# A change to a kernel

A Trainium2 kernel in Tile for eight cores. Each change is traced through the code before it is run; then its result is given, and at the end why.

## The inputs

From the reference program:

~~~python
kernel_name = 'mk_perceiver_d1_seqx_r2_71a59c'
~~~

The reference program's inputs, by name, type and shape, before any split over the cores:

~~~text
x: bfloat16 [16, 64, 1024]
ctx_2048: bfloat16 [16, 1601, 1024]
L0_xattn_conv_w: bfloat16 [64, 64]
L0_xattn_conv_b: bfloat16 [64]
L0_xattn_bn_gamma: bfloat16 [64]
L0_xattn_bn_beta: bfloat16 [64]
L0_attn_Wq: bfloat16 [1024, 1024]
L0_attn_Wk: bfloat16 [1024, 1024]
L0_attn_Wv: bfloat16 [1024, 1024]
L0_attn_Wo: bfloat16 [1024, 1024]
L0_attn_lambda_q1: bfloat16 [64]
L0_attn_lambda_k1: bfloat16 [64]
L0_attn_lambda_q2: bfloat16 [64]
L0_attn_lambda_k2: bfloat16 [64]
L0_attn_g: bfloat16 [128]
L0_ffn_W1: bfloat16 [4096, 1024]
L0_ffn_b1: bfloat16 [4096]
L0_ffn_W2: bfloat16 [1024, 4096]
L0_ffn_b2: bfloat16 [1024]
~~~

## The kernel

This version passes the check below.

~~~python
import math
from concourse import mybir
from concourse.bass import MemoryType
from concourse.masks import make_identity
from concourse.replica_groups import get_cc_xor_peer_info
BF = mybir.dt.bfloat16
F32 = mybir.dt.float32
I16 = mybir.dt.int16
ALU = mybir.AluOpType
AF = mybir.ActivationFunctionType
AX = mybir.AxisListType
ALL = ("core_a", "core_b", "hbm")
GROUPS = [list(range(8))]
LAMBDA_INIT = 0.8 - 0.6 * math.exp(-0.3 * 12)
M = 1601
CHUNKS = [((12, 0, 1), 0, 321), ((2, 3, 4, 5), 384, 512), ((6, 7, 8, 9), 896, 512), ((10, 11), 1408, 256)]
CH = {mt: ci for ci, (ts, _, _) in enumerate(CHUNKS) for mt in ts}
ECOL = {mt: m0 + sum(65 if u == 12 else 128 for u in ts[:ts.index(mt)]) for ts, m0, _ in CHUNKS for mt in ts}
RND = 192.0
def input_shard_spec():
    return {
        "x": (ALL, None, None),
        "ctx_2048": (ALL, None, None),
        "L0_ffn_W1": (ALL, None),
        "L0_ffn_b1": (ALL,),
        "L0_ffn_W2": (None, ALL),
    }
def kernel(tc, ins, outs):
    nc = tc.nc
    x = ins["x"].rearrange("b c n -> (b c) n")
    ctx = ins["ctx_2048"]
    out = outs[0].rearrange("b c n -> (b c) n")
    V, A, G, T = nc.vector, nc.scalar, nc.gpsimd, nc.tensor
    EN = mybir.EngineType
    order = tc.manual_schedule(engines={EN.PE, EN.DVE, EN.Activation, EN.SP})
    order.__enter__()
    def ap3(t, k):
        return t[:].rearrange("p (a b) -> p a b", a=k)
    pers = tc.alloc_tile_pool(name="pers", bufs=1)
    psum = tc.alloc_tile_pool(name="psum", bufs=1, space=MemoryType.PSUM)
    def mm(name):
        return psum.tile([128, 512], F32, name=name, tag="mm", bufs=5)
    def tp(name):
        return psum.tile([128, 8, 128], BF, name=name, tag="tp", bufs=3)
    def P(shape, dt, name):
        return pers.tile(shape, dt, name=name)
    x_bf = P([128, 1024], BF, "x_bf")
    x1 = P([128, 1024], F32, "x1")
    x1b = P([128, 1024], BF, "x1b")
    x1T = P([128, 8, 128], BF, "x1T")
    xx1 = P([128, 1024], F32, "xx1")
    x1c = x1
    tt = x1
    x2 = P([128, 1024], F32, "x2")
    xnb = x1b
    wq = P([128, 8, 1024], BF, "wq")
    wk = P([128, 8, 1024], BF, "wk")
    wv = P([128, 8, 1024], BF, "wv")
    w1T = P([128, 8, 512], BF, "w1T")
    w2T = P([128, 4, 1024], BF, "w2T")
    idn = P([128, 128], BF, "idn")
    idf = P([128, 128], F32, "idf")
    onesf = P([128, 128], F32, "onesf")
    comb = P([128, 128], F32, "comb")
    maskb = P([128, 8, 64], BF, "maskb")
    nhalf = P([128, 8], F32, "nhalf")
    wc = P([128, 130], BF, "wc")
    wcn = P([128, 128], BF, "wcn")
    smb = P([128, 4], BF, "smb")
    smf = P([128, 4], F32, "smf")
    cb, gam, bet = smf[:, 0:1], smf[:, 1:2], smf[:, 2:3]
    gab = P([128, 1], BF, "gab")
    lq = P([128, 4, 64], F32, "lq")
    b1 = P([128, 4], F32, "b1")
    b2 = P([128, 1024], BF, "b2")
    abd = P([128, 8, 128], BF, "abd")
    s_i = [0]
    def sc(n=1):
        a = s_i[0]
        s_i[0] += 1
        return P([128, n], F32, f"sc{a}")
    wpool = tc.alloc_tile_pool(name="wpool", bufs=1)
    ctxp = tc.alloc_tile_pool(name="ctxp", bufs=1)
    G.memset(wcn[:], 0.0)
    nc.sync.dma_start(out=x_bf[:], in_=x)
    cx = [ctxp.tile([128, 13, 1024], BF, name=f"cx{b}") for b in range(2)]
    wn = [wpool.tile([128, 4096], BF, name=f"wn{j}") for j in range(2)]
    def load_ctx(b, t0, t1):
        nc.sync.dma_start(out=cx[b][:, t0:t1, :], in_=ctx[b, t0 * 128:t1 * 128, :].rearrange("(t p) n -> p t n", p=128))
    for b in range(2):
        nc.sync.dma_start(out=cx[b][0:65, 12, :], in_=ctx[b, 1536:1601, :])
    for t0 in range(0, 12, 2):
        for b in range(2):
            load_ctx(b, t0, t0 + 2)
    for h in range(2):
        r = slice(64 * h, 64 * h + 64)
        nc.sync.dma_start(out=wcn[r, r], in_=ins["L0_xattn_conv_w"][:, :])
    for h in range(2):
        nc.sync.dma_start(out=wn[0][:, h * 2048:(h + 1) * 2048].rearrange("p (t n) -> p t n", t=2), in_=ins["L0_ffn_W1"][h * 256:(h + 1) * 256, :].rearrange("(t p) n -> p t n", p=128))
    for h in range(2):
        r = slice(64 * h, 64 * h + 64)
        for i, n in enumerate(("L0_xattn_conv_b", "L0_xattn_bn_gamma", "L0_xattn_bn_beta")):
            nc.sync.dma_start(out=smb[r, i:i + 1], in_=ins[n][:].unsqueeze(1))
    for h in range(2):
        nc.sync.dma_start(out=wn[1][:, h * 2048:(h + 1) * 2048].rearrange("p (t n) -> p t n", t=4), in_=ins["L0_ffn_W2"][h * 512:(h + 1) * 512, :].rearrange("(t p) n -> p t n", p=128))
    def load_w(t, name, h0=0, h1=4):
        for h in range(h0, h1):
            nc.sync.dma_start(out=t[:, 2 * h:2 * h + 2, :], in_=ins[name][h * 256:(h + 1) * 256, :].rearrange("(t p) n -> p t n", p=128))
    load_w(wq, "L0_attn_Wq")
    nc.sync.dma_start(out=gab[:], in_=ins["L0_attn_g"][:].unsqueeze(1))
    lqb = P([128, 4, 64], BF, "lqb")
    b1b = P([128, 4], BF, "b1b")
    for i, n in enumerate(["q1", "k1", "q2", "k2"]):
        nc.sync.dma_start(out=lqb[:, i, :], in_=ins["L0_attn_lambda_" + n][:].partition_broadcast(128))
    nc.sync.dma_start(out=b1b[:], in_=ins["L0_ffn_b1"][:].rearrange("(t p) -> p t", p=128))
    nc.sync.dma_start(out=b2[:], in_=ins["L0_ffn_b2"][:].partition_broadcast(128))
    load_w(wk, "L0_attn_Wk", 0, 2)
    bw = P([128, 4], F32, "bw")
    wmt = P([128, 512], BF, "wmt")
    V.memset(wmt[:], 0.0)
    def warm(n):
        pd = mm("warm")
        for i in range(n):
            T.matmul(pd[:], lhsT=wmt[:, 0:128], rhs=wmt[:], start=True, stop=True)
    warm(9)
    make_identity(nc, idn[:])
    G.memset(nhalf[:], -0.5)
    G.memset(bw[:], 0.0)
    def rstd_of(var, eps, n=1):
        ve, r = sc(n), sc(n)
        V.tensor_scalar(out=ve[:], in0=var, scalar1=eps, scalar2=None, op0=ALU.add)
        G.tensor_tensor(out=r[:], in0=ve[:], in1=nhalf[:, 0:n], op=ALU.pow)
        return r
    def stats(src):
        st, mv = P([128, 12], F32, f"st{s_i[0]}"), sc(2)
        for h in range(2):
            V.bn_stats(out=st[:, 6 * h:6 * h + 6], in_=src[:, 512 * h:512 * h + 512])
        V.bn_aggr(out=mv[:], in_=st[:])
        return mv
    def norm_T(dst, nb, src, mv, rs):
        nmr = sc()
        V.scalar_tensor_tensor(out=nmr[:], in0=mv[:, 0:1], scalar=-1.0, in1=rs[:], op0=ALU.mult, op1=ALU.mult)
        A.activation(out=nb[:, 512:1024], in_=src[:, 512:1024], func=AF.Identity, bias=nmr[:], scale=rs[:])
        V.tensor_scalar(out=nb[:, 0:512], in0=src[:, 0:512], scalar1=mv[:, 0:1], scalar2=rs[:], op0=ALU.subtract, op1=ALU.mult)
        yield
        for h in range(2):
            pt = tp("ptx")
            for k in range(4):
                T.transpose(pt[:, k, :], nb[:, h * 512 + k * 128:h * 512 + (k + 1) * 128], idn[:])
            (A.copy if h else V.tensor_copy)(out=dst[:, 4 * h:4 * h + 4, :], in_=pt[:, 0:4, :])
        yield
    mv = stats(x_bf)
    rs = rstd_of(mv[:, 1:2], 1e-5)
    ln1 = norm_T(x1T, x1b, x_bf, mv, rs)
    next(ln1)
    E = ctxp.tile([128, 1664], BF, name="E")
    nmx = P([128, 4], F32, "nmx")
    rsum = P([128, 4], F32, "rsum")
    cT = {}
    def energies(ci):
        _, m0, w = CHUNKS[ci]
        en = mm("en")
        for k in range(8):
            if k == 5:
                yield
            for b in range(2):
                T.matmul(en[b * 64:b * 64 + 64, 0:w], lhsT=x1T[:, k, b * 64:b * 64 + 64], rhs=cT[ci, b][:, k, 0:w], start=k == 0, stop=k == 7)
        V.tensor_reduce(out=nmx[:, ci:ci + 1], in_=en[:, 0:w], axis=AX.X, op=ALU.max, negate=True)
        A.activation(out=E[:, m0:m0 + w], in_=en[:, 0:w], func=AF.Exp, bias=nmx[:, ci:ci + 1], accum_out=rsum[:, ci:ci + 1])
        yield
    def background(s):
        if s == 1:
            next(ln1)
        if s == 3:
            G.tensor_scalar(out=x1[:], in0=x_bf[:], scalar1=mv[:, 0:1], scalar2=rs[:], op0=ALU.subtract, op1=ALU.mult)
            G.tensor_tensor(out=xx1[:], in0=x_bf[:], in1=x1[:], op=ALU.add)
            G.memset(maskb[:], 0.0)
            G.affine_select(out=maskb[0:64], in_=maskb[0:64], compare_op=ALU.is_ge, fill=-1e30, base=0, pattern=[[0, 8], [-1, 64]], channel_multiplier=1)
            G.affine_select(out=maskb[64:128], in_=maskb[64:128], compare_op=ALU.is_ge, fill=-1e30, base=0, pattern=[[0, 8], [-1, 64]], channel_multiplier=1)
            G.memset(onesf[:], 1.0)
            G.memset(abd[:], 0.0)
            G.memset(wc[:, 128:130], 0.0)
            G.memset(wc[0:64, 128:129], 1.0)
            G.memset(wc[64:128, 129:130], 1.0)
        if s == 6:
            G.tensor_copy(out=idf[:], in_=idn[:])
            G.tensor_tensor(out=comb[:, 0:64], in0=idf[:, 0:64], in1=idf[:, 64:128], op=ALU.add)
            G.tensor_scalar(out=comb[:, 64:128], in0=comb[:, 0:64], scalar1=1.0 / 16, scalar2=None, op0=ALU.mult)
            G.tensor_copy(out=comb[:, 0:64], in_=comb[:, 64:128])
    lp = P([128, 2, 64], F32, "lp")
    ls, le, lam, gsc = sc(2), sc(2), sc(), sc()
    steps = [(12, 0), (12, 1)] + [(mt, b) for t0 in range(0, 12, 2) for b in range(2) for mt in (t0, t0 + 1)]
    due = {}
    for s, (mt, b) in enumerate(steps):
        ci = CH[mt]
        e0 = ECOL[mt] - CHUNKS[ci][1]
        if (ci, b) not in cT:
            cT[ci, b] = wpool.tile([128, 8, 512], BF, name=f"cT{b}", bufs=2)
        ms = min(128, M - mt * 128)
        pt = psum.tile([128, 8, 128], BF, name="ptc", tag="mm", bufs=5) if s % 3 == 2 else tp("ptc")
        for k in range(8):
            T.transpose(pt[:, k, 0:ms], cx[b][0:ms, mt, k * 128:(k + 1) * 128], idn[0:ms, 0:ms])
        dst = cT[ci, b][:, :, e0:e0 + ms]
        if s == 24 or s < 24 and s % 5 in (1, 3):
            A.copy(out=dst, in_=pt[:, :, 0:ms])
        else:
            V.tensor_copy(out=dst, in_=pt[:, :, 0:ms])
        background(s)
        if all(st in steps[:s + 1] for st in steps if CH[st[0]] == ci):
            due[s + 2] = ci
        if s in due:
            e = energies(due.pop(s))
            next(e)
            if s == 23:
                late_e = e
            else:
                next(e)
    assert len(steps) == 26 and list(due.values()) == [3]
    next(late_e)
    for _ in energies(3):
        pass
    pw = tp("pw")
    T.transpose(pw[:, 0, :], wcn[:], idn[:])
    V.tensor_copy(out=wc[:, 0:128], in_=pw[:, 0, :])
    warm(9)
    nm, f, tot, rt = sc(), sc(4), sc(), sc()
    V.tensor_reduce(out=nm[:], in_=nmx[:], axis=AX.X, op=ALU.min)
    A.activation(out=f[:], in_=nmx[:], func=AF.Exp, bias=nm[:], scale=-1.0)
    ft, fr = sc(4), sc(4)
    V.tensor_tensor_reduce(out=ft[:], in0=f[:], in1=rsum[:], scale=1.0, scalar=0.0, op0=ALU.mult, op1=ALU.add, accum_out=tot[:])
    V.reciprocal(out=rt[:], in_=tot[:])
    V.tensor_scalar(out=fr[:], in0=f[:], scalar1=rt[:], scalar2=None, op0=ALU.mult)
    wcs = P([128, 4, 130], BF, "wcs")
    for ci in range(4):
        if ci % 2:
            A.activation(out=wcs[:, ci, :], in_=wc[:], func=AF.Copy, scale=fr[:, ci:ci + 1])
        else:
            V.tensor_scalar(out=wcs[:, ci, :], in0=wc[:], scalar1=fr[:, ci:ci + 1], scalar2=None, op0=ALU.mult)
    aT = ctxp.tile([128, 13, 2, 64], BF, name="aT")
    pas = []
    def attnT_mm(g0):
        n = 1 if g0 == 12 else 3
        pa = mm("pa")
        ms = 128 if g0 < 12 else 65
        for i in range(n):
            mt = g0 + i
            T.matmul(pa[0:ms, i * 130:i * 130 + 130], lhsT=E[:, ECOL[mt]:ECOL[mt] + ms], rhs=wcs[:, CH[mt], :], start=True, stop=True)
        pas.append((g0, n, ms, pa))
    dens = {}
    def attnT_den(g0, n, ms, pa):
        pav = pa[0:ms, 0:n * 130].rearrange("p (i c) -> p i c", c=130)
        den = dens[g0] = P([128, 3, 2], F32, f"den{g0}")
        V.tensor_scalar(out=den[0:ms, 0:n, :], in0=pav[:, :, 128:130], scalar1=1e-9, scalar2=None, op0=ALU.add)
    def attnT_norm(g0, n, ms, pa):
        pav, den = pa[0:ms, 0:n * 130].rearrange("p (i c) -> p i c", c=130), dens[g0]
        V.tensor_tensor(out=aT[0:ms, g0:g0 + n, :, :], in0=pav[:, :, 0:128].rearrange("p i (b c) -> p i b c", b=2),
                        in1=den[0:ms, 0:n, :].unsqueeze(3).to_broadcast([ms, n, 2, 64]), op=ALU.mult)
    def xr_mm(xr, c0, w, mts):
        for mt in mts:
            ms = 128 if mt < 12 else 65
            for b in range(2):
                T.matmul(xr[b * 64:b * 64 + 64, 0:w], lhsT=aT[0:ms, mt, b, :], rhs=cx[b][0:ms, mt, c0:c0 + w], start=mt == mts[0], stop=mt == mts[-1])
    bst = P([128, 18], F32, "bst")
    def t_stats(i, xr, c0, w):
        V.tensor_tensor(out=tt[:, c0:c0 + w], in0=x1c[:, c0:c0 + w], in1=xr[:, 0:w], op=ALU.subtract)
        V.bn_stats(out=bst[:, 6 * i:6 * i + 6], in_=tt[:, c0:c0 + w])
    G.tensor_copy(out=smf[:, 0:3], in_=smb[:, 0:3])
    G.tensor_scalar(out=x1c[:], in0=x1[:], scalar1=cb, scalar2=None, op0=ALU.subtract)
    for g0 in (12, 0, 3, 6, 9):
        attnT_mm(g0)
    a1 = wpool.tile([128, 4096], BF, name="a1", tag="cT0", bufs=2)
    a2 = wpool.tile([128, 4096], BF, name="a2", tag="cT0", bufs=2)
    for q in range(4):
        A.activation(out=a1[:, q * 1024:q * 1024 + 1024], in_=wn[0][:, q * 1024:q * 1024 + 1024], func=AF.Abs)
    G.tensor_tensor(out=a1[:, 0:1024].bitcast(I16), in0=a1[:, 0:1024].bitcast(I16), in1=a1[:, 1024:2048].bitcast(I16), op=ALU.max)
    def recip(g0, n, ms, pa):
        V.reciprocal(out=dens[g0][0:ms, 0:n, :], in_=dens[g0][0:ms, 0:n, :])
    for group in (pas[0:2], pas[2:4], pas[4:5]):
        for p in group:
            attnT_den(*p)
        for p in group:
            recip(*p)
        for p in group:
            attnT_norm(*p)
    MTS = [12] + list(range(12))
    xr0 = mm("xr")
    xr_mm(xr0, 0, 512, MTS)
    xr1, xr2 = mm("xr"), mm("xr")
    xr_mm(xr1, 512, 384, MTS)
    xr_mm(xr2, 896, 128, MTS)
    V.tensor_tensor(out=a1[:, 2048:3072], in0=a1[:, 2048:3072], in1=a1[:, 3072:4096], op=ALU.max)
    V.tensor_tensor(out=a1[:, 0:1024], in0=a1[:, 0:1024], in1=a1[:, 2048:3072], op=ALU.max)
    V.tensor_tensor(out=tt[:, 0:512], in0=x1c[:, 0:512], in1=xr0[:, 0:512], op=ALU.subtract)
    V.tensor_tensor(out=a1[:, 0:512], in0=a1[:, 0:512], in1=a1[:, 512:1024], op=ALU.max)
    V.bn_stats(out=bst[:, 0:6], in_=tt[:, 0:512])
    V.tensor_tensor(out=a1[:, 0:256], in0=a1[:, 0:256], in1=a1[:, 256:512], op=ALU.max)
    V.tensor_reduce(out=bw[:, 2:3], in_=a1[:, 0:256], axis=AX.X, op=ALU.max)
    t_stats(1, xr1, 512, 384)
    t_stats(2, xr2, 896, 128)
    for q in range(4):
        A.activation(out=a2[:, q * 1024:q * 1024 + 1024], in_=wn[1][:, q * 1024:q * 1024 + 1024], func=AF.Abs)
    ctxp.release()
    late = tc.alloc_tile_pool(name="late", bufs=1)
    wo = late.tile([128, 8, 1024], BF, name="wo")
    x3 = late.tile([128, 1024], F32, name="x3")
    V.bn_aggr(out=bw[:, 0:2], in_=bst[:])
    V.scalar_tensor_tensor(out=bw[:, 1:2], in0=bw[:, 0:1], scalar=bw[:, 0:1], in1=bw[:, 1:2], op0=ALU.mult, op1=ALU.add)
    def allgather(dst, src):
        with tc.collective(replica_groups=GROUPS, shared_outs=[dst], sems=1) as cc:
            (recv,) = cc.sems
            cc.remote_dma_broadcast_einops(dst, src, remote_sem=recv, repeat="R p f -> S p R f")
            cc.wait_inc(recv, 16, acquire=[dst])
    ball = P([128, 8, 4], F32, "ball")
    allgather(ball[:], bw[:])
    G.tensor_copy(out=wk[0:1, 4, 0:4], in_=ball[0:1, 0, 0:4])
    load_w(wk, "L0_attn_Wk", 2, 4)
    load_w(wo, "L0_attn_Wo")
    load_w(wv, "L0_attn_Wv")
    V.tensor_copy(out=lq[:], in_=lqb[:])
    V.tensor_copy(out=b1[:], in_=b1b[:])
    V.tensor_tensor(out=lp[:], in0=lq[:, 0:4:2, :], in1=lq[:, 1:4:2, :], op=ALU.mult)
    V.tensor_reduce(out=ls[:], in_=lp[:], axis=AX.X, op=ALU.add)
    A.activation(out=le[:], in_=ls[:], func=AF.Exp)
    V.tensor_tensor(out=lam[:], in0=le[:, 0:1], in1=le[:, 1:2], op=ALU.subtract)
    V.tensor_scalar(out=lam[:], in0=lam[:], scalar1=LAMBDA_INIT, scalar2=None, op0=ALU.add)
    V.tensor_scalar(out=gsc[:], in0=gab[:], scalar1=1.0 - LAMBDA_INIT, scalar2=None, op0=ALU.mult)
    def allmax(src):
        pm = mm("pm")
        T.transpose(pm[:, 0:128], src.to_broadcast([128, 128]), idf[:])
        r = sc()
        V.tensor_reduce(out=r[:], in_=pm[:, 0:128], axis=AX.X, op=ALU.max)
        return r
    warm(11)
    pb = mm("pb")
    T.matmul(pb[:, 0:32], lhsT=comb[:], rhs=ball[:].rearrange("p r f -> p (r f)"), start=True, stop=True)
    wgm = sc(2)
    V.tensor_reduce(out=wgm[:, 0:1], in_=ball[:, :, 2], axis=AX.X, op=ALU.max)
    bm = sc(2)
    V.tensor_reduce(out=bm[:], in_=pb[:, 0:32].rearrange("p (r f) -> p f r", f=4)[:, 0:2, :], axis=AX.X, op=ALU.add)
    bvar, bsc, bbi = sc(), sc(), sc()
    V.scalar_tensor_tensor(out=bvar[:], in0=bm[:, 0:1], scalar=bm[:, 0:1], in1=bm[:, 1:2], op0=ALU.mult, op1=ALU.subtract, reverse1=True)
    brs = rstd_of(bvar[:], 1e-5)
    dl, ndl = sc(2), sc(2)
    def delta(j):
        r = allmax(wgm[:, j:j + 1])
        V.tensor_scalar(out=dl[:, j:j + 1], in0=r[:], scalar1=0.05, scalar2=None, op0=ALU.mult)
        V.tensor_scalar(out=ndl[:, j:j + 1], in0=r[:], scalar1=-0.05, scalar2=None, op0=ALU.mult)
    delta(0)
    V.tensor_tensor(out=bsc[:], in0=brs[:], in1=gam, op=ALU.mult)
    V.scalar_tensor_tensor(out=bbi[:], in0=bm[:, 0:1], scalar=bsc[:], in1=bet, op0=ALU.mult, op1=ALU.subtract, reverse1=True)
    warm(16)
    st2, mv2 = P([128, 12], F32, "st2"), sc(2)
    h0, h1 = slice(0, 512), slice(512, 1024)
    A.activation(out=tt[:, h0], in_=tt[:, h0], func=AF.Relu, bias=bbi[:], scale=bsc[:])
    V.tensor_scalar(out=tt[:, h1], in0=tt[:, h1], scalar1=bsc[:], scalar2=bbi[:], op0=ALU.mult, op1=ALU.add)
    sx, nmean = sc(2), sc()
    V.scalar_tensor_tensor(out=x2[:, h1], in0=tt[:, h1], scalar=0.0, in1=xx1[:, h1], op0=ALU.max, op1=ALU.add, accum_out=sx[:, 1:2])
    V.scalar_tensor_tensor(out=x2[:, h0], in0=tt[:, h0], scalar=1.0, in1=xx1[:, h0], op0=ALU.mult, op1=ALU.add, accum_out=sx[:, 0:1])
    V.tensor_scalar(out=nmean[:], in0=sx[:, 0:1], scalar1=sx[:, 1:2], scalar2=-1.0 / 1024, op0=ALU.add, op1=ALU.mult)
    xnT = x1T
    A.activation(out=xnb[:, h1], in_=x2[:, h1], func=AF.Identity, bias=nmean[:])
    V.tensor_scalar(out=xnb[:, h0], in0=x2[:, h0], scalar1=nmean[:], scalar2=None, op0=ALU.add)
    for h in range(2):
        pt = tp("ptx")
        for k in range(4):
            T.transpose(pt[:, k, :], xnb[:, h * 512 + k * 128:h * 512 + (k + 1) * 128], idn[:])
        (A.copy if h else V.tensor_copy)(out=xnT[:, 4 * h:4 * h + 4, :], in_=pt[:, 0:4, :])
    V.bn_stats(out=st2[:, 0:6], in_=x2[:, h0])
    V.bn_stats(out=st2[:, 6:12], in_=x2[:, h1])
    V.bn_aggr(out=mv2[:], in_=st2[:])
    rs2 = rstd_of(mv2[:, 1:2], 1e-5)
    def rows_of(r, dst):
        dgr = late.tile([128, 128], F32, name=f"dgr{s_i[0]}")
        V.tensor_scalar(out=dgr[:], in0=idf[:], scalar1=r[:], scalar2=None, op0=ALU.mult)
        yield
        pr = tp("pr")[:].rearrange("p a b -> p (a b)").bitcast(F32)[:, 0:128]
        T.matmul(pr, lhsT=onesf[:], rhs=dgr[:], start=True, stop=True)
        A.copy(out=dst, in_=pr)
        yield
    rk, rs8 = late.tile([128, 128], F32, name="rk"), sc()
    xnS = late.tile([128, 8, 128], BF, name="xnS", tag="onb")
    tn, gq = {}, {}
    def tern(j, q, i):
        if q == 0 and i == 0:
            gq[j] = wpool.tile([128, 4096], BF, name="g1", tag="cT0", bufs=2)
            tn[j] = wpool.tile([128, 4096], BF, name=f"tn{j}", tag="cT1", bufs=2)
        qs = slice(q * 1024, q * 1024 + 1024)
        if i == 0:
            V.tensor_scalar(out=gq[j][:, qs], in0=wn[j][:, qs], scalar1=dl[:, j:j + 1], scalar2=None, op0=ALU.is_gt)
        elif i == 1:
            V.tensor_scalar(out=tn[j][:, qs], in0=wn[j][:, qs], scalar1=ndl[:, j:j + 1], scalar2=None, op0=ALU.is_lt)
        else:
            V.tensor_tensor(out=tn[j][:, qs], in0=gq[j][:, qs], in1=tn[j][:, qs], op=ALU.subtract)
    def ternary(j, q):
        for i in range(3):
            tern(j, q, i)
    def w_transpose(j, ht, copy, tag="tp"):
        pt = psum.tile([128, 8, 128], BF, name="ptw", tag=tag, bufs=3 if tag == "tp" else 5)
        for k in range(8):
            c0 = ht * 1024 + k * 128
            T.transpose(pt[:, k, :], tn[j][:, c0:c0 + 128], idn[:])
        if j == 0:
            copy(out=w1T[:, :, ht * 128:ht * 128 + 128], in_=pt[:])
        else:
            copy(out=w2T[:, :, ht * 256:ht * 256 + 256].rearrange("p t (d q) -> p d t q", d=2), in_=pt[:].rearrange("p (d t) q -> p d t q", d=2))
    dg = [sc(2), sc(2)]
    pd = []
    def traces(i0, i1):
        if i0 == 0:
            pd.append(mm("pd"))
        for i in range(i0, i1):
            bs = slice(i * 128, i * 128 + 128)
            T.matmul(pd[0][:, 0:128], lhsT=wn[0][:, bs], rhs=tn[0][:, bs], start=i == 0, stop=i == 31)
    cnt = sc(4)
    def count(q):
        qs = slice(q * 1024, q * 1024 + 1024)
        A.activation(out=gq[0][:, qs], in_=tn[0][:, qs], func=AF.Square, accum_out=cnt[:, q:q + 1])
    def traces_end():
        junk = late.tile([128, 128], F32, name="junk")
        V.tensor_tensor(out=junk[:], in0=pd[0][:, 0:128], in1=idf[:], op=ALU.mult)
        V.tensor_reduce(out=dg[0][:, 0:1], in_=junk[:], axis=AX.X, op=ALU.add)
        V.tensor_reduce(out=dg[0][:, 1:2], in_=cnt[:], axis=AX.X, op=ALU.add)
    alpha = sc(2)
    def alpha_exchange(j):
        dall = P([128, 8, 2], F32, f"dall{j}")
        allgather(dall[:], dg[j][:])
        return dall
    def alpha_end(j, dall):
        dr, ds, nn = sc(2), sc(2), sc()
        V.tensor_reduce(out=dr[:], in_=dall[:].rearrange("p r f -> p f r"), axis=AX.X, op=ALU.add)
        pa2 = mm("pa2")
        T.matmul(pa2[:, 0:2], lhsT=onesf[:], rhs=dr[:], start=True, stop=True)
        V.tensor_copy(out=ds[:], in_=pa2[:, 0:2])
        V.tensor_scalar(out=nn[:], in0=ds[:, 1:2], scalar1=1.0, scalar2=None, op0=ALU.max)
        V.reciprocal(out=nn[:], in_=nn[:])
        V.tensor_tensor(out=alpha[:, j:j + 1], in0=ds[:, 0:1], in1=nn[:], op=ALU.mult)
    qT = x_bf[:].rearrange("p (k t) -> p k t", k=8)
    kT = P([128, 8, 128], BF, "kT")
    def proj(w, src, dst, g, copy, between=None, at=3):
        pq = mm("pq")
        for j in range(4):
            if j == at and between:
                between()
            for k in range(8):
                T.matmul(pq[:, j * 128:j * 128 + 128], lhsT=w[:, k, (4 * g + j) * 128:(4 * g + j + 1) * 128], rhs=src[:, k, :], start=k == 0, stop=k == 7)
        copy(out=dst[:, 4 * g:4 * g + 4, :], in_=pq[:].rearrange("p (j t) -> p j t", j=4))
    def scores(g):
        sps = [mm("sps"), mm("sps")]
        mk = maskb[:, 0:4, :].rearrange("p h s -> p (h s)")
        for c in range(2):
            T.matmul(sps[c][:, 0:256], lhsT=idn[:], rhs=mk, start=True, stop=False)
        for h in range(4):
            for b in range(2):
                for c in range(2):
                    T.matmul(sps[c][b * 64:b * 64 + 64, h * 64:h * 64 + 64], lhsT=qT[c * 64:c * 64 + 64, 4 * g + h, b * 64:b * 64 + 64],
                             rhs=kT[c * 64:c * 64 + 64, 4 * g + h, b * 64:b * 64 + 64], start=False, stop=False)
        for c in range(2):
            T.matmul(sps[c][:, 0:256], lhsT=idn[:], rhs=mk, start=False, stop=True)
        return [p[:, 0:256].rearrange("p (h s) -> p h s", h=4) for p in sps]
    eps = [sc(4), sc(4)]
    s3s = []
    def softmax(g, sps):
        s3 = late.tile([128, 8, 64], F32, name=f"s3{g}")
        s3s.append(s3)
        mx, sm, r = sc(8), sc(8), sc(8)
        for c in range(2):
            V.tensor_reduce(out=mx[:, 4 * c:4 * c + 4], in_=sps[c], axis=AX.X, op=ALU.max)
        for c in range(2):
            V.tensor_tensor(out=s3[:, 4 * c:4 * c + 4, :], in0=sps[c], in1=mx[:, 4 * c:4 * c + 4].unsqueeze(2).to_broadcast([128, 4, 64]), op=ALU.subtract)
        yield
        A.activation(out=s3[:], in_=s3[:], func=AF.Exp, scale=rs8[:])
        yield
        V.tensor_reduce(out=sm[:], in_=s3[:], axis=AX.X, op=ALU.add)
        V.reciprocal(out=r[:, 4:8], in_=sm[:, 4:8])
        V.scalar_tensor_tensor(out=r[:, 0:4], in0=r[:, 4:8], scalar=lam[:], in1=sm[:, 0:4], op0=ALU.mult, op1=ALU.mult)
        V.tensor_tensor(out=s3[:, 4:8, :], in0=s3[:, 4:8, :], in1=r[:, 0:4].unsqueeze(2).to_broadcast([128, 4, 64]), op=ALU.mult)
        for b in range(2):
            rr = slice(b * 64, b * 64 + 64)
            V.tensor_tensor(out=abd[rr, 4 * g:4 * g + 4, rr], in0=s3[rr, 0:4, :], in1=s3[rr, 4:8, :], op=ALU.subtract)
        V.scalar_tensor_tensor(out=eps[g][:], in0=sm[:, 0:4], scalar=1e-5, in1=sm[:, 0:4], op0=ALU.mult, op1=ALU.mult)
        yield
    vv = late.tile([128, 1024], BF, name="vv")
    def vproj(h, between=None):
        pv = mm("pv")
        for k in range(8):
            if k == 4 and between:
                between()
            T.matmul(pv[:], lhsT=xnS[:, k, :], rhs=wv[:, k, h * 512:h * 512 + 512], start=k == 0, stop=k == 7)
        A.copy(out=vv[:, h * 512:h * 512 + 512], in_=pv[:])
    atT = late.tile([128, 8, 128], BF, name="atT")
    onb = late.tile([128, 1024], BF, name="onb", tag="onb")
    oT = late.tile([128, 8, 128], BF, name="oT", tag="oT")
    osq = late.tile([128, 8, 128], F32, name="osq", tag="osq")
    def av(g, copy):
        pt = tp("pta")
        for h in range(4):
            T.transpose(pt[:, h, :], abd[:, 4 * g + h, :], idn[:])
        copy(out=atT[:, 4 * g:4 * g + 4, :], in_=pt[:, 0:4, :])
        yield
        p = mm("po")
        for j in range(4):
            h = 4 * g + j
            T.matmul(p[:, j * 128:j * 128 + 128], lhsT=atT[:, h, :], rhs=vv[:, h * 128:h * 128 + 128], start=True, stop=True)
        p3 = p[:].rearrange("p (j e) -> p j e", j=4)
        ss, ve, rq = sc(4), sc(4), sc(4)
        for j in range(4):
            A.activation(out=osq[:, 4 * g + j, :], in_=p3[:, j, :], func=AF.Square, accum_out=ss[:, j:j + 1])
        yield
        V.scalar_tensor_tensor(out=ve[:], in0=ss[:], scalar=1.0 / 128, in1=eps[g][:], op0=ALU.mult, op1=ALU.add)
        G.tensor_tensor(out=rq[:], in0=ve[:], in1=nhalf[:, 0:4], op=ALU.pow)
        yield
        V.tensor_tensor(out=onb[:, g * 512:g * 512 + 512].rearrange("p (j e) -> p j e", j=4), in0=p3,
                        in1=rq[:].unsqueeze(2).to_broadcast([128, 4, 128]), op=ALU.mult)
        yield
        pt = tp("ptx")
        for k in range(4):
            T.transpose(pt[:, k, :], onb[:, (4 * g + k) * 128:(4 * g + k + 1) * 128], idn[:])
        V.tensor_scalar(out=oT[:, 4 * g:4 * g + 4, :], in0=pt[:, 0:4, :], scalar1=gsc[:], scalar2=None, op0=ALU.mult)
        yield
    a2h = x1[:].bitcast(BF)
    for q in range(0, 2048, 1024):
        G.tensor_tensor(out=a2h[:, q:q + 1024].bitcast(I16), in0=a2[:, q:q + 1024].bitcast(I16), in1=a2[:, 2048 + q:3072 + q].bitcast(I16), op=ALU.max)
    rows2 = rows_of(rs2, rk[:])
    wom, womb = P([128, 8], F32, "wom"), P([128, 8], BF, "womb")
    wsm = late.tile([128, 6, 64], F32, name="wsm")
    wjunk = late.tile([128, 1024], BF, name="wjunk")
    wm2 = sc()
    wall = P([128, 8, 1], F32, "wall")
    V.tensor_tensor(out=a2[:, 0:1024], in0=a2h[:, 0:1024], in1=a2h[:, 1024:2048], op=ALU.max)
    V.tensor_scalar(out=rs8[:], in0=rs2[:], scalar1=0.125, scalar2=None, op0=ALU.mult)
    next(rows2)
    V.tensor_tensor(out=a2[:, 0:512], in0=a2[:, 0:512], in1=a2[:, 512:1024], op=ALU.max)
    V.tensor_reduce(out=wm2[:], in_=a2[:, 0:512], axis=AX.X, op=ALU.max)
    allgather(wall[:], wm2[:])
    wt = x1[:].rearrange("p (a n) -> p a n", a=2)
    for h in range(1, 4):
        src = wo[:, 2 * h:2 * h + 2, :]
        G.tensor_tensor(out=wt, in0=src[:, :, 0:512], in1=src[:, :, 512:1024], op=ALU.add)
        for w in (256, 128):
            G.tensor_tensor(out=wt[:, :, 0:w], in0=wt[:, :, 0:w], in1=wt[:, :, w:2 * w], op=ALU.add)
        G.tensor_tensor(out=wsm[:, 2 * h - 2:2 * h, :], in0=wt[:, :, 0:64], in1=wt[:, :, 64:128], op=ALU.add)
    for w in (32, 16, 8, 4, 2):
        G.tensor_tensor(out=wsm[:, :, 0:w], in0=wsm[:, :, 0:w], in1=wsm[:, :, w:2 * w], op=ALU.add)
    G.tensor_tensor(out=wom[:, 2:8].unsqueeze(2), in0=wsm[:, :, 0:1], in1=wsm[:, :, 1:2], op=ALU.add)
    def wo_half(i, h):
        for k in range(4 * h, 4 * h + 4):
            T.matmul(pw2[i][:, 0:256], lhsT=oT[:, k, :], rhs=wo[:, k, i * 256:i * 256 + 256], start=k == 0, stop=k == 7)
    proj(wq, xnT, qT, 0, A.copy)
    def scaled_x():
        next(rows2)
        for h in range(2):
            V.tensor_tensor(out=xnS[:, 4 * h:4 * h + 4, :], in0=xnT[:, 4 * h:4 * h + 4, :], in1=rk[:].unsqueeze(1).to_broadcast([128, 4, 128]), op=ALU.mult)
    proj(wq, xnT, qT, 1, A.copy, scaled_x, 1)
    for k in range(2):
        A.activation(out=wjunk[:], in_=wo[:, k, :], func=AF.Copy, accum_out=wom[:, k:k + 1])
    G.tensor_scalar(out=womb[:], in0=wom[:], scalar1=1.0 / 1024, scalar2=None, op0=ALU.mult)
    ternary(0, 0)
    ternary(0, 1)
    proj(wk, xnS, kT, 0, A.copy)
    count(0)
    ternary(0, 2)
    tern(0, 3, 0)
    count(1)
    ss = []
    def first_scores():
        s0 = softmax(0, scores(0))
        ss.append(s0)
        next(s0)
    proj(wk, xnS, kT, 1, A.copy, first_scores)
    s0 = ss[0]
    next(s0)
    w_transpose(0, 0, A.copy)
    tern(0, 3, 1)
    s1 = softmax(1, scores(1))
    next(s1)
    next(s1)
    next(s0)
    dmy = sc()
    w_transpose(0, 1, A.copy)
    vproj(0)
    w_transpose(0, 2, A.copy)
    traces(0, 4)
    av0, av1 = av(0, A.copy), av(1, V.tensor_copy)
    next(av0)
    next(s1)
    vproj(1, lambda: next(av0))
    next(av0)
    next(av1)
    traces(4, 16)
    next(av1)
    next(av0)
    tern(0, 3, 2)
    next(av0)
    next(av1)
    w_transpose(0, 3, A.copy)
    count(2)
    pw2 = [mm("pw2") for _ in range(4)]
    for i in range(2):
        wo_half(i, 0)
    traces(16, 22)
    next(av1)
    next(av1)
    wo_half(2, 0)
    wo_half(3, 0)
    traces(22, 32)
    V.tensor_reduce(out=wgm[:, 1:2], in_=wall[:].rearrange("p r f -> p (r f)"), axis=AX.X, op=ALU.max)
    count(3)
    st3, mv3 = P([128, 12], F32, "st3"), sc(2)
    nm3 = sc()
    pmn = tp("pmn")[:].rearrange("p a b -> p (a b)").bitcast(F32)
    for k in range(8):
        T.matmul(pmn[:, 0:1], lhsT=oT[:, k, :], rhs=womb[:, k:k + 1], start=k == 0, stop=k == 7)
    V.scalar_tensor_tensor(out=nm3[:], in0=pmn[:, 0:1], scalar=-1.0, in1=nmean[:], op0=ALU.mult, op1=ALU.add)
    KP = [(0, 1), (1, 1), (2, 2), (4, 2), (6, 2)]
    xf = [late.tile([128, 128 * n], BF, name=f"xf{k0}") for k0, n in KP]
    def wo_mm(i):
        wo_half(i, 1)
        for c0 in ((0, 128) if i == 0 else (0,)):
            c1 = c0 + 128 if i == 0 else 256
            cs = slice(i * 256 + c0, i * 256 + c1)
            V.scalar_tensor_tensor(out=x3[:, cs], in0=pw2[i][:, c0:c1], scalar=nm3[:], in1=x2[:, cs], op0=ALU.add, op1=ALU.add)
    def xf_T(i):
        pt = tp("ptx")[:].rearrange("p a b -> p (a b)").bitcast(F32)
        k0, n = KP[i]
        for k in range(n):
            T.transpose(pt[:, k * 128:k * 128 + 128], x3[:, (k0 + k) * 128:(k0 + k + 1) * 128], idf[:])
        A.copy(out=xf[i][:], in_=pt[:, 0:128 * n])
    wo_mm(0)
    wo_mm(1)
    V.bn_stats(out=st3[:, 0:6], in_=x3[:, 0:512])
    xf_T(0)
    xf_T(1)
    wo_mm(2)
    xf_T(2)
    delta(1)
    wo_mm(3)
    V.bn_stats(out=st3[:, 6:12], in_=x3[:, 512:1024])
    V.bn_aggr(out=mv3[:], in_=st3[:])
    xf_T(3)
    xf_T(4)
    A.activation(out=dmy[:], in_=nhalf[:, 0:1], func=AF.Gelu)
    traces_end()
    rloc = late.tile([128, 128], F32, name="rloc")
    dall0 = P([128, 8, 2], F32, "dall0")
    xall = [wv[:, k0:k0 + n, :].rearrange("p a (c f) -> p (a c) f", f=128 * n) for k0, n in KP]
    rall = xx1[:].rearrange("p (r t) -> p r t", r=8)
    with tc.collective(replica_groups=GROUPS, shared_outs=xall + [dall0[:]], sems=6) as cc:
        for i in range(5):
            cc.remote_dma_broadcast_einops(xall[i], xf[i][:], remote_sem=cc.sems[i], repeat="R p f -> S p R f")
        cc.remote_dma_broadcast_einops(dall0[:], dg[0][:], remote_sem=cc.sems[5], repeat="R p f -> S p R f")
        for i in range(5):
            cc.wait_inc(cc.sems[i], 16, acquire=[xall[i]])
        cc.wait_inc(cc.sems[5], 16, acquire=[dall0[:]])
    rs3 = rstd_of(mv3[:, 1:2], 1e-5)
    rows3 = rows_of(rs3, rloc[:])
    next(rows3)
    dg4 = P([128, 2, 4], F32, "dg4")
    xv = [t.rearrange("p r (k t) -> p r k t", k=n) for t, (_, n) in zip(xall, KP)]
    hT = late.tile([128, 4, 1024], BF, name="hT")
    def sums_a(q):
        qs = slice(q * 1024, q * 1024 + 1024)
        A.activation(out=gq[0][:, qs], in_=tn[1][:, qs], func=AF.Square, accum_out=dg4[:, 1, q:q + 1])
    def sums_v(q):
        qs = slice(q * 1024, q * 1024 + 1024)
        V.tensor_tensor_reduce(out=gq[1][:, qs], in0=wn[1][:, qs], in1=tn[1][:, qs], scale=1.0, scalar=0.0, op0=ALU.mult, op1=ALU.add, accum_out=dg4[:, 0, q:q + 1])
    for th in range(2):
        ph = {}
        for i, (k0, n) in enumerate(KP):
            for ht in range(4):
                if i == 0:
                    ph[ht] = mm("ph")
                for k in range(n):
                    T.matmul(ph[ht][:], lhsT=w1T[:, k0 + k, ht * 128:ht * 128 + 128], rhs=xv[i][:, 4 * th:4 * th + 4, k, :], start=k0 + k == 0, stop=k0 + k == 7)
                if i == 4:
                    u = x1[:, ht % 2 * 512:ht % 2 * 512 + 512]
                    V.tensor_tensor(out=u.rearrange("p (r t) -> p r t", r=4), in0=ph[ht][:].rearrange("p (r t) -> p r t", r=4), in1=rall[:, 4 * th:4 * th + 4, :], op=ALU.mult)
                    A.activation(out=hT[:, ht, th * 512:th * 512 + 512], in_=u, func=AF.Gelu, bias=b1[:, ht:ht + 1], scale=alpha[:, 0:1])
            if th == 0 and i == 0:
                ternary(1, 0)
            if th == 0 and i == 2:
                next(rows3)
                allgather(rall, rloc[:])
                tern(1, 1, 0)
                tern(1, 1, 1)
            if th == 0 and i == 3:
                alpha_end(0, dall0)
            if th == 0 and i == 4:
                tern(1, 1, 2)
                ternary(1, 2)
                ternary(1, 3)
            if th == 1 and i in (1, 2):
                for q in (2 * i - 2, 2 * i - 1):
                    w_transpose(1, q, V.tensor_copy)
            if th == 1 and i == 3:
                for q in range(4):
                    sums_a(q)
                sums_v(0)
    yf = late.tile([128, 1024], F32, name="yf", tag="osq")
    D = [(0, 512), (512, 256), (768, 128), (896, 128)]
    ym = sc(5)
    yrecv = [wk[:].rearrange("p a n -> p (a n)")[:, 8 * c0:8 * (c0 + w)].rearrange("p (c f) -> p c f", c=8) for c0, w in D]
    ysend = [wq[:].rearrange("p a n -> p (a n)")[:, 8 * c0:8 * (c0 + w)].rearrange("p (c f) -> p c f", c=8) for c0, w in D]
    def ysum(i, d, c0, w, on_pe):
        ds_ = slice(c0, c0 + w)
        rs_ = slice(c0 - D[d][0], c0 - D[d][0] + w)
        if on_pe:
            ps = mm("ps")
            for r in range(8):
                T.matmul(ps[:, 0:w], lhsT=idn[:], rhs=yrecv[d][:, r, rs_], start=r == 0, stop=r == 7)
            src = ps[:, 0:w]
        else:
            src = yf[:, ds_]
            V.tensor_tensor(out=src, in0=yrecv[d][:, 0, rs_], in1=yrecv[d][:, 1, rs_], op=ALU.add)
            for r in range(2, 8):
                V.tensor_tensor(out=src, in0=src, in1=yrecv[d][:, r, rs_], op=ALU.add)
        V.scalar_tensor_tensor(out=yf[:, ds_], in0=src, scalar=alpha[:, 1:2], in1=b2[:, ds_], op0=ALU.mult, op1=ALU.add)
        V.tensor_reduce(out=ym[:, i:i + 1], in_=yf[:, ds_], axis=AX.X, op=ALU.max, apply_absolute_value=True)
    for d, (c0, w) in enumerate(D):
        for r in range(8):
            py = mm("py")
            for ht in range(4):
                T.matmul(py[:, 0:w], lhsT=hT[:, ht, r * 128:r * 128 + 128], rhs=w2T[:, ht, c0:c0 + w], start=ht == 0, stop=ht == 3)
            (V.tensor_copy if d == 0 and r % 2 else A.copy)(out=ysend[d][:, r, :], in_=py[:, 0:w])
            if d == 0 and r in (0, 1, 3):
                sums_v((r + 3) // 2)
            if d == 0 and r == 5:
                V.tensor_reduce(out=dg[1][:], in_=dg4[:], axis=AX.X, op=ALU.add)
                dall1 = alpha_exchange(1)
        with tc.collective(replica_groups=GROUPS, shared_outs=[yrecv[d]], sems=1) as cc:
            (recv,) = cc.sems
            cc.remote_dma_broadcast_einops(yrecv[d], ysend[d], remote_sem=recv, rearrange="R p S f -> S p R f")
            cc.wait_inc(recv, 16, acquire=[yrecv[d]])
        if d == 1:
            alpha_end(1, dall1)
            ysum(0, 0, 0, 256, False)
    ysum(1, 0, 256, 256, True)
    for d in range(1, len(D)):
        ysum(d + 1, d, *D[d], True)
    yall = P([128, 8, 5], F32, "yall")
    allgather(yall[:], ym[:])
    yg = sc()
    V.tensor_reduce(out=yg[:], in_=yall[:].rearrange("p r f -> p (r f)"), axis=AX.X, op=ALU.max)
    gm = allmax(yg[:])
    scl, inv, nscl, seven = sc(), sc(), sc(), sc()
    G.memset(seven[:], 7.0)
    V.tensor_scalar(out=scl[:], in0=gm[:], scalar1=1.0 / 7, scalar2=1e-8, op0=ALU.mult, op1=ALU.add)
    V.reciprocal(out=inv[:], in_=scl[:])
    V.scalar_tensor_tensor(out=nscl[:], in0=scl[:], scalar=-RND, in1=nm3[:], op0=ALU.mult, op1=ALU.subtract)
    ob = late.tile([128, 1024], BF, name="ob", tag="onb")
    zb = late.tile([128, 1024], BF, name="zb", tag="oT")
    oall = [wv[:, 2 * q:2 * q + 2, :].rearrange("p a (c f) -> p (a c) f", f=256) for q in range(4)]
    ov = out.rearrange("(r p) n -> p r n", p=128)
    for q in range(4):
        qs = slice(q * 256, q * 256 + 256)
        if q == 0:
            A.activation(out=x3[:, qs], in_=x3[:, qs], func=AF.Identity, bias=nscl[:])
            V.tensor_scalar(out=yf[:, qs], in0=yf[:, qs], scalar1=inv[:], scalar2=-7.0, op0=ALU.mult, op1=ALU.max)
            V.tensor_scalar(out=zb[:, qs], in0=yf[:, qs], scalar1=7.0, scalar2=RND, op0=ALU.min, op1=ALU.add)
        else:
            A.activation(out=yf[:, qs], in_=yf[:, qs], func=AF.Relu, scale=inv[:], bias=seven[:])
            A.activation(out=x3[:, qs], in_=x3[:, qs], func=AF.Identity, bias=nscl[:])
            V.tensor_scalar(out=zb[:, qs], in0=yf[:, qs], scalar1=14.0, scalar2=RND - 7.0, op0=ALU.min, op1=ALU.add)
        V.scalar_tensor_tensor(out=ob[:, qs], in0=zb[:, qs], scalar=scl[:], in1=x3[:, qs], op0=ALU.mult, op1=ALU.add)
    with tc.collective(replica_groups=GROUPS, shared_outs=oall, sems=4) as cc:
        for arm in tc.SwitchCoreId([EN.Pool]):
            r = arm.logical % 8
            if r:
                peer = get_cc_xor_peer_info(arm.logical, r, node_id_4=arm.node_id_4)
                for q in range(4):
                    cc.remote_dma(oall[q][:, r, :], ob[:, q * 256:q * 256 + 256], remote_sem=cc.sems[q], pid=peer.peer_pid, routing_id=peer.peer_routing_id, dma_engine_mask=peer.peer_dma_mask)
            else:
                cc.wait_entry_barrier(synchronizes=[])
                inc = sum(bin(get_cc_xor_peer_info(arm.logical + p, p, node_id_4=arm.node_id_4).peer_dma_mask).count("1") for p in range(1, 8))
                for q in range(4):
                    cc.wait_inc(cc.sems[q], inc, acquire=[oall[q]])
    for arm in tc.SwitchCoreId([EN.SP], n=128):
        if arm.logical % 8 == 0:
            for q in range(4):
                qs = slice(q * 256, q * 256 + 256)
                nc.sync.dma_start(out=ov[:, 0, qs], in_=ob[:, qs])
            for q in range(4):
                qs = slice(q * 256, q * 256 + 256)
                nc.sync.dma_start(out=ov[:, 1:8, qs], in_=oall[q][:, 1:8, :])
    order.__exit__(None, None, None)
    late.release()
    wpool.release()
    psum.release()
    pers.release()
~~~

## The check

Each version is built for the chip and then run in the instruction-level simulator with its race detector on. The run must end, and the outputs must be finite and agree with the reference within bounds. A version can fail by a data race, a semaphore race, a deadlock, NaN or inf, wrong values, a read of memory that it has not written, or a refusal by the build. The simulator fills memory that was never written with NaN and refuses most reads of bytes that still belong to an earlier tile. Tile gives a tile its slot at its first write; tiles of one tag take their slots in the order in which the code first writes them, while other ready work may be reordered; a deadlock over slots is found when the kernel is built.

## Change 1, to the kernel above

~~~diff
--- before.py
+++ after.py
@@ -503,7 +503,10 @@
             T.matmul(p[:, j * 128:j * 128 + 128], lhsT=atT[:, h, :], rhs=vv[:, h * 128:h * 128 + 128], start=True, stop=True)
         p3 = p[:].rearrange("p (j e) -> p j e", j=4)
         ss, ve, rq = sc(4), sc(4), sc(4)
-        for j in range(4):
+        if g:
+            A.activation(out=osq[:, 6:8, :], in_=p3[:, 2:4, :], func=AF.Square)
+            V.tensor_reduce(out=ss[:, 2:4], in_=osq[:, 6:8, :], axis=AX.X, op=ALU.add)
+        for j in range(2 if g else 4):
             A.activation(out=osq[:, 4 * g + j, :], in_=p3[:, j, :], func=AF.Square, accum_out=ss[:, j:j + 1])
         yield
         V.scalar_tensor_tensor(out=ve[:], in0=ss[:], scalar=1.0 / 128, in1=eps[g][:], op0=ALU.mult, op1=ALU.add)
@@ -515,7 +518,10 @@
         pt = tp("ptx")
         for k in range(4):
             T.transpose(pt[:, k, :], onb[:, (4 * g + k) * 128:(4 * g + k + 1) * 128], idn[:])
-        V.tensor_scalar(out=oT[:, 4 * g:4 * g + 4, :], in0=pt[:, 0:4, :], scalar1=gsc[:], scalar2=None, op0=ALU.mult)
+        if g:
+            V.tensor_scalar(out=oT[:, 4 * g:4 * g + 4, :], in0=pt[:, 0:4, :], scalar1=gsc[:], scalar2=None, op0=ALU.mult)
+        else:
+            A.activation(out=oT[:, 4 * g:4 * g + 4, :], in_=pt[:, 0:4, :], func=AF.Copy, scale=gsc[:])
         yield
     a2h = x1[:].bitcast(BF)
     for q in range(0, 2048, 1024):
@@ -539,9 +545,6 @@
         for w in (256, 128):
             G.tensor_tensor(out=wt[:, :, 0:w], in0=wt[:, :, 0:w], in1=wt[:, :, w:2 * w], op=ALU.add)
         G.tensor_tensor(out=wsm[:, 2 * h - 2:2 * h, :], in0=wt[:, :, 0:64], in1=wt[:, :, 64:128], op=ALU.add)
-    for w in (32, 16, 8, 4, 2):
-        G.tensor_tensor(out=wsm[:, :, 0:w], in0=wsm[:, :, 0:w], in1=wsm[:, :, w:2 * w], op=ALU.add)
-    G.tensor_tensor(out=wom[:, 2:8].unsqueeze(2), in0=wsm[:, :, 0:1], in1=wsm[:, :, 1:2], op=ALU.add)
     def wo_half(i, h):
         for k in range(4 * h, 4 * h + 4):
             T.matmul(pw2[i][:, 0:256], lhsT=oT[:, k, :], rhs=wo[:, k, i * 256:i * 256 + 256], start=k == 0, stop=k == 7)
@@ -553,7 +556,6 @@
     proj(wq, xnT, qT, 1, A.copy, scaled_x, 1)
     for k in range(2):
         A.activation(out=wjunk[:], in_=wo[:, k, :], func=AF.Copy, accum_out=wom[:, k:k + 1])
-    G.tensor_scalar(out=womb[:], in0=wom[:], scalar1=1.0 / 1024, scalar2=None, op0=ALU.mult)
     ternary(0, 0)
     ternary(0, 1)
     proj(wk, xnS, kT, 0, A.copy)
@@ -587,22 +589,23 @@
     next(av0)
     next(av1)
     traces(4, 16)
+    tern(0, 3, 2)
+    next(av1)
     next(av1)
     next(av0)
-    tern(0, 3, 2)
+    V.tensor_reduce(out=wom[:, 2:8], in_=wsm[:], axis=AX.X, op=ALU.add)
+    V.tensor_scalar(out=womb[:], in0=wom[:], scalar1=1.0 / 1024, scalar2=None, op0=ALU.mult)
+    w_transpose(0, 3, A.copy)
+    traces(16, 24)
     next(av0)
-    next(av1)
-    w_transpose(0, 3, A.copy)
     count(2)
+    traces(24, 32)
     pw2 = [mm("pw2") for _ in range(4)]
-    for i in range(2):
-        wo_half(i, 0)
-    traces(16, 22)
+    wo_half(0, 0)
     next(av1)
     next(av1)
-    wo_half(2, 0)
-    wo_half(3, 0)
-    traces(22, 32)
+    for i in range(1, 4):
+        wo_half(i, 0)
     V.tensor_reduce(out=wgm[:, 1:2], in_=wall[:].rearrange("p r f -> p (r f)"), axis=AX.X, op=ALU.max)
     count(3)
     st3, mv3 = P([128, 12], F32, "st3"), sc(2)
~~~

### Trace

1. Hunks in order.
 - `av` stage 2, g=1: one `A.activation` squares `p3[:, 2:4, :]` into `osq[:, 6:8, :]`, `V.tensor_reduce` writes `ss[:, 2:4]`, and the accumulating loop shrinks to j=0,1. It touches the `po` bank (tag mm), `osq` and `ss`.
 - `av` stage 5, g=0: the `oT[:, 0:4]` evacuation moves from V to `A.activation(func=AF.Copy, scale=gsc[:])`. It touches a tp bank.
 - Removed: the Pool halving tree on `wsm` and the final add into `wom[:, 2:8]`.
 - Removed: the Pool scaling into `womb`.
 - Order of stages: `tern(0, 3, 2)`, av1 stages, `traces` ranges, `w_transpose(0, 3)` and `wo_half` calls move. V now makes `wom[:, 2:8]` and `womb`.

2. Stage 2 for g=1 by index. `osq` is [128, 8, 128] F32, and `p` is [128, 512] F32 viewed as [128, 4, 128]. The merged call covers heads j=2,3, so 4*1+2=6 and 7, which matches `osq[:, 6:8, :]`. The reduce takes [128, 2, 128] over X to [128, 2], which is the shape of `ss[:, 2:4]`. The loop then runs j=0 into `osq[:, 4]` with `ss[:, 0:1]`, and j=1 into `osq[:, 5]` with `ss[:, 1:2]`. All four columns of `ss` are written before `V.scalar_tensor_tensor(out=ve[:], in0=ss[:]...)`. For g=0 the loop is still range(4). ACT may read PSUM and write fp32 to SBUF, and the reduction output is F32, so no low-precision accumulation arises.

3. Does V touch the `po` bank while ACT reads it? The Trainium skill's PSUM page says ScalarE and VectorE reads of one bank and quadrant at the same time collide. The new reduce reads `osq`, which is SBUF. V first reads `po` in stage 4, through `in0=p3`; Tile orders two engines on one bank, and stage 4 also needs `rq`, which descends from every column of `ss` and so from every ACT read. That data chain separates the two.

4. Stage 5 for g=0. `A.activation(out=oT[:, 0:4, :], in_=pt[:, 0:4, :], func=AF.Copy, scale=gsc[:])`. `gsc` is a [128, 1] F32 tile written by V long before. ACT may read BF from PSUM at element alignment; the ScalarE page gives per-partition pointer scales for the affine. The output is [128, 4, 128] BF in SBUF. The arithmetic is the same product, pt × gsc. The bytes `oT[:, 0:4]` and `oT[:, 4:8]` have different writers now, but they are disjoint and the readers depend on each.

5. The `wom` sum. Pool still writes `wsm[:, 2 * h - 2:2 * h, :]` for h=1 (0:2), h=2 (2:4), h=3 (4:6), each 64 wide after 1024→512→256→128→64. So all of [128, 6, 64] is written. The reduce over X sums 64 values per row, giving [128, 6] into `wom[:, 2:8]`; row 0 is k=2 and row 5 is k=7. The removed tree went 64→32→…→2 in place, with the final add into `wom[:, 2:8]`, and produced the same totals, apart from rounding order. `wom[:, 0:2]` comes from the ACT `accum_out` loop over k=0,1, issued earlier. Then `V.tensor_scalar(out=womb[:], in0=wom[:]...)` covers all 8 columns.

6. Is `womb` written before it is read? The only reader is `rhs=womb[:, k:k + 1]` in the `pmn` loop, after `count(3)`. The writer is traced far ahead of it. Tile adds the cross-engine wait and the V-to-V wait on `wom`, so the same-engine stale read that the VectorE page warns about has its semaphore.

7. Count the generator steps. av0: stage 1, stage 2 inside `vproj(1, ...)`, stage 3, then after the change stage 4 just ahead of the `wom` reduce and stage 5 after `traces(16, 24)`. That is five. av1: stage 1 before `traces(4, 16)`, stages 2 and 3 after `tern(0, 3, 2)`, stages 4 and 5 after `wo_half(0, 0)`. Five again. No stage is lost and `StopIteration` is not reached.

8. av1 inputs at the earlier stages. Stage 2 reads `atT[:, 4:8]`, written by stage 1's V copy, and `vv[:, 512:1024]`, written by the `A.copy` closing `vproj(1)`. Stage 3 reads `eps[1]`, written in the third `next(s1)` before `vproj(1)`. All precede.

9. `tern(0, 3, 2)` against its readers. It reads `gq[0]` and `tn[0]` columns 3072:4096, written by `tern(0, 3, 0)` and `tern(0, 3, 1)`. `w_transpose(0, 3)` reads columns 3072 to 4095, later. `traces(16, 24)` reads i=16..23, columns 2048 to 3071, quarter 2, made by `ternary(0, 2)`. `traces(24, 32)` reads quarter 3, after `tern(0, 3, 2)`. The ranges 0:4, 4:16, 16:24, 24:32 cover 0..31 once, with start only at i=0 and stop at 31. `count(2)` writes `gq[0]` quarter 2, whose last use was `ternary(0, 2)`; `count(3)` writes quarter 3 after the subtract read it.

10. PSUM slots, tag mm, 5 banks. Could the new order exceed them on the in-order engines? At `vproj(1)`: pd, pv, po0 make three. At av1 stage 2: pd, po0, po1, with pv freed by its ACT copy; the score tiles were freed by each softmax's first stage. av0 stage 4 frees po0. The four `mm("pw2")` calls take no slot until written: `wo_half(0, 0)` makes pd, po1, pw2[0], three. av1 stage 4 is V reading po1, traced before `wo_half(1..3, 0)`, so the peak is pd plus four pw2, exactly 5. PE waiting for po1's slot would wait on V work that needs only `rq` and po1, neither of which needs later PE work. The next mm tile, `pm` in `delta(1)`, follows `wo_mm(0)`, whose V read frees pw2[0].

11. Tag tp, 3 banks. `ptw` from `w_transpose(0, 3)`, then `ptx` of av0, `ptx` of av1, then `pmn`. ACT evacuates the first two in issue order and V the third. ACT order is the w_transpose copy, the oT copy, `count(2)`; each waits on PE work issued before it.

12. Does the V reduce on `wsm` close a cycle with Pool? Pool's `wsm` work needs the `wo` DMAs and `wt`, a view of `x1`; V's earlier reads through `a2h` precede it on V. Pool also owes `rq` for av0 and av1, whose inputs V writes before the reduce. Nothing Pool must do before `wsm` depends on V work after it. The wait may be long but ends.

13. Shared tags in `late`. `onb` takes the slot of `xnS` at av0 stage 4, after `vproj(1)`, the last reader of `xnS`, was issued on PE. `yf` takes `osq`'s slot much later; the new V reduce, the only reader of `osq`, is one more access the release depends on. `oT`'s first writer is now ACT, and `zb` comes at the end.

14. PE accumulation: `wo_half(i, 0)` starts at k=0 in its own bank over columns 0:256, and `wo_half(i, 1)` closes with k=7. pd's group, stopped at i=31 before `wo_half(0, 0)`, sits in another bank, so none of these `start`s clears its bits.

15. Weighing. No place yields a fault. The tightest points are the mm peak of five, closed by the av1 stage 4 call ahead of `for i in range(1, 4)`, and the riskiest new access, V's reduce of Pool-written `wsm`, closed by the full `wsm[:, 2 * h - 2:2 * h, :]` writes. The remaining doubt is a builder rule not visible in the printed lines. The forecast is a pass.

Verdict before the run: it passes the check (chance of passing: 92 in 100).

### Result

The version passed the check.

## Why change 1 passed

A near version was refused by the build:

~~~text
AssertionError: custom_op TENSOR_TENSOR_REDUCE: in0 and in1 are both PSUM; copy one to SBUF first
~~~

From that version to this one:

~~~diff
--- before.py
+++ after.py
@@ -504,9 +504,9 @@
         p3 = p[:].rearrange("p (j e) -> p j e", j=4)
         ss, ve, rq = sc(4), sc(4), sc(4)
-        for j in range(4):
-            if g and j > 1:
-                V.tensor_tensor_reduce(out=osq[:, 4 * g + j, :], in0=p3[:, j, :], in1=p3[:, j, :], scale=1.0, scalar=0.0, op0=ALU.mult, op1=ALU.add, accum_out=ss[:, j:j + 1])
-            else:
-                A.activation(out=osq[:, 4 * g + j, :], in_=p3[:, j, :], func=AF.Square, accum_out=ss[:, j:j + 1])
+        if g:
+            A.activation(out=osq[:, 6:8, :], in_=p3[:, 2:4, :], func=AF.Square)
+            V.tensor_reduce(out=ss[:, 2:4], in_=osq[:, 6:8, :], axis=AX.X, op=ALU.add)
+        for j in range(2 if g else 4):
+            A.activation(out=osq[:, 4 * g + j, :], in_=p3[:, j, :], func=AF.Square, accum_out=ss[:, j:j + 1])
         yield
         V.scalar_tensor_tensor(out=ve[:], in0=ss[:], scalar=1.0 / 128, in1=eps[g][:], op0=ALU.mult, op1=ALU.add)
~~~

The place most easily broken is the squaring of heads 2 and 3 for g=1, where the source `p3` is a view of the PSUM tile `p`. The near version ran `V.tensor_tensor_reduce(... in0=p3[:, j, :], in1=p3[:, j, :] ...)`, and the build refused it: "in0 and in1 are both PSUM; copy one to SBUF first". The rule comes from the message, and the Trainium skill's PSUM page agrees: a VectorE instruction may take at most one tensor input from PSUM, and a second reads as zeros with no error.

This version squares with `A.activation(out=osq[:, 6:8, :], in_=p3[:, 2:4, :], func=AF.Square)`, one PSUM input on ScalarE. V then reduces `osq[:, 6:8, :]`, which is SBUF, into `ss[:, 2:4]`. With the loop over j=0,1, all four columns of `ss` are written before `ve` is formed.

The moved sum holds because Pool fills all six 64-wide rows of `wsm` (0:2, 2:4, 4:6) before V reduces them into `wom[:, 2:8]`. The PSUM order holds because av1's stage 4 is issued before `wo_half(1, 0)` to `wo_half(3, 0)`, leaving `pd` and four `pw2` tiles in five slots.

On a chip. No chip run of this version is shown, and a pass in the simulator leaves that open.

The trace in hindsight. The forecast was right. Steps 2 and 3 decided it: the square reads PSUM once on ScalarE, and the reduce reads only SBUF `osq`. Step 2 tested legality but did not name the two-PSUM-input rule that refused the near version.

Step 11 is false at "each waits on PE work issued before it" for `count(2)`: it squares quarter 2 of `tn[0]`, which V made in `ternary(0, 2)`, into `gq[0]`, and waits on no PE instruction. That V work is issued earlier, so the conclusion stands.

Step 15 left "a builder rule not visible" open; the result settles it for the build.

To carry over. When squares of a PSUM tile move between ScalarE and VectorE, count the PSUM tensor inputs of each VectorE instruction: passing one PSUM view as both `in0` and `in1` counts as two.
